# Rotating mask buffers built on the Vector engine, pointer-scalar operands, and a bias-fold job split into four parts

A Trainium2 kernel in raw Bass, reviewed for correctness before it was run.

## The reference

~~~python
import numpy as np
import jax
import jax.numpy as jnp
def _softmax(x, axis=-1):
    return jax.nn.softmax(x, axis=axis)
def _gelu(x):
    return jax.nn.gelu(x, approximate=True)
def _silu(x):
    return jax.nn.silu(x)
def _sigmoid(x):
    return jax.nn.sigmoid(x)
def _layernorm(x, axis=-1, eps=1e-05):
    m = jnp.mean(x, axis=axis, keepdims=True)
    v = jnp.var(x, axis=axis, keepdims=True)
    return (x - m) / jnp.sqrt(v + eps)
def _scatter_add(tgt, idx, src, axis=0):
    return tgt.at[idx].add(src)
def _segment_sum(src, seg, n):
    return jax.ops.segment_sum(src, seg, n)
kernel_name = 'mk_adj_seq_d2_adj_r2_1f9991'
def setup_inputs(seed: int=0):
    np.random.seed(seed)
    _w = jnp.asarray
    def _rec_inputs():
        import jax
        import jax.numpy as jnp
        _gk = jax.random.key(seed)
        x = 7.22e-05 + 1 * jax.random.normal(jax.random.fold_in(_gk, 1), (16, 512, 256), jnp.float32)
        _a = jax.random.bernoulli(jax.random.fold_in(_gk, 2), 0.0078125, (16, 512, 512))
        _a = jnp.logical_or(_a, jnp.swapaxes(_a, -1, -2))
        _a = jnp.logical_or(_a, jnp.eye(512, dtype=bool))
        adj = _a.astype(jnp.int32)
        return (x, adj)
    x, adj = _rec_inputs()
    def _L0_gnn_setup():
        import jax, jax.numpy as jnp
        import numpy as np
        B, N, E, FF, L = (8, 1024, 256, 128, 2)
        LN_EPS = 1e-05
        SCALE = float(np.sqrt(FF))
        def layer_norm(x, g, b):
            m = jnp.mean(x, axis=-1, keepdims=True)
            v = jnp.mean(jnp.square(x - m), axis=-1, keepdims=True)
            return (x - m) * jax.lax.rsqrt(v + LN_EPS) * g + b
        key = jax.random.key(seed)
        ks = jax.random.split(key, 9)
        s = 0.02
        node_fts = jax.random.normal(ks[0], (B, N, E), jnp.float32)
        rel_edges = jax.random.randint(ks[1], (B, N, N), 0, 2, jnp.int32)
        Wq = jax.random.normal(ks[2], (L, FF, E), jnp.float32) * s
        bq = jnp.zeros((L, FF), jnp.float32)
        Wk = jax.random.normal(ks[3], (L, FF, E), jnp.float32) * s
        bk = jnp.zeros((L, FF), jnp.float32)
        Wc = jax.random.normal(ks[4], (L, E, E), jnp.float32) * s
        ln_g = jnp.ones((L, E), jnp.float32)
        ln_b = jnp.zeros((L, E), jnp.float32)
        return {'node_fts': node_fts, 'rel_edges': rel_edges, 'Wq': Wq, 'bq': bq, 'Wk': Wk, 'bk': bk, 'Wc': Wc, 'ln_g': ln_g, 'ln_b': ln_b}
    _L0_gnn_all = _L0_gnn_setup()
    _L0_gnn_in = {k: v for k, v in _L0_gnn_all.items() if k in ('Wq', 'bq', 'Wk', 'bk', 'Wc', 'ln_g', 'ln_b')}
    del _L0_gnn_all
    def _L1_gnn_setup():
        import jax, jax.numpy as jnp
        import numpy as np
        B, N, D, H = (4, 1024, 256, 8)
        HD = D // H
        EPS = 1e-05
        key = jax.random.key(seed)
        ks = jax.random.split(key, 12)
        x = jax.random.normal(ks[0], (B, N, D), dtype=jnp.float32)
        adj = jax.random.randint(ks[1], (B, N, N), 0, 2, dtype=jnp.int32)
        adj = jnp.maximum(adj, jnp.eye(N, dtype=jnp.int32)[None, :, :])
        s = 1.0 / np.sqrt(D)
        Wq = jax.random.uniform(ks[2], (D, D), jnp.float32, -s, s)
        bq = jnp.zeros((D,), jnp.float32)
        Wk = jax.random.uniform(ks[3], (D, D), jnp.float32, -s, s)
        bk = jnp.zeros((D,), jnp.float32)
        Wv = jax.random.uniform(ks[4], (D, D), jnp.float32, -s, s)
        bv = jnp.zeros((D,), jnp.float32)
        Wo = jax.random.uniform(ks[5], (D, D), jnp.float32, -s, s)
        bo = jnp.zeros((D,), jnp.float32)
        gamma = jnp.ones((D,), jnp.float32)
        beta = jnp.zeros((D,), jnp.float32)
        return {'x': x, 'adj': adj, 'Wq': Wq, 'bq': bq, 'Wk': Wk, 'bk': bk, 'Wv': Wv, 'bv': bv, 'Wo': Wo, 'bo': bo, 'gamma': gamma, 'beta': beta}
    _L1_gnn_all = _L1_gnn_setup()
    _L1_gnn_in = {k: v for k, v in _L1_gnn_all.items() if k in ('Wq', 'bq', 'Wk', 'bk', 'Wv', 'bv', 'Wo', 'bo', 'gamma', 'beta')}
    del _L1_gnn_all
    return {'x': x, 'adj': adj, 'L0_gnn_Wq': _L0_gnn_in['Wq'], 'L0_gnn_bq': _L0_gnn_in['bq'], 'L0_gnn_Wk': _L0_gnn_in['Wk'], 'L0_gnn_bk': _L0_gnn_in['bk'], 'L0_gnn_Wc': _L0_gnn_in['Wc'], 'L0_gnn_ln_g': _L0_gnn_in['ln_g'], 'L0_gnn_ln_b': _L0_gnn_in['ln_b'], 'L1_gnn_Wq': _L1_gnn_in['Wq'], 'L1_gnn_bq': _L1_gnn_in['bq'], 'L1_gnn_Wk': _L1_gnn_in['Wk'], 'L1_gnn_bk': _L1_gnn_in['bk'], 'L1_gnn_Wv': _L1_gnn_in['Wv'], 'L1_gnn_bv': _L1_gnn_in['bv'], 'L1_gnn_Wo': _L1_gnn_in['Wo'], 'L1_gnn_bo': _L1_gnn_in['bo'], 'L1_gnn_gamma': _L1_gnn_in['gamma'], 'L1_gnn_beta': _L1_gnn_in['beta']}
def reference(x, adj, L0_gnn_Wq, L0_gnn_bq, L0_gnn_Wk, L0_gnn_bk, L0_gnn_Wc, L0_gnn_ln_g, L0_gnn_ln_b, L1_gnn_Wq, L1_gnn_bq, L1_gnn_Wk, L1_gnn_bk, L1_gnn_Wv, L1_gnn_bv, L1_gnn_Wo, L1_gnn_bo, L1_gnn_gamma, L1_gnn_beta):
    import jax
    import jax.numpy as jnp
    def _L0_gnn_ref(node_fts, rel_edges, Wq, bq, Wk, bk, Wc, ln_g, ln_b):
        import jax, jax.numpy as jnp
        import numpy as np
        B, N, E, FF, L = (8, 1024, 256, 128, 2)
        LN_EPS = 1e-05
        SCALE = float(np.sqrt(FF))
        def layer_norm(x, g, b):
            m = jnp.mean(x, axis=-1, keepdims=True)
            v = jnp.mean(jnp.square(x - m), axis=-1, keepdims=True)
            return (x - m) * jax.lax.rsqrt(v + LN_EPS) * g + b
        x = node_fts
        mask = rel_edges == 0
        for k in range(L):
            q = jnp.einsum('bnd,fd->bnf', x, Wq[k]) + bq[k]
            kk = jnp.einsum('bnd,fd->bnf', x, Wk[k]) + bk[k]
            scores = jnp.einsum('bof,bif->boi', q, kk) / SCALE
            scores = jnp.where(mask, -10000000000.0, scores)
            attn = jax.nn.softmax(scores, axis=2)
            attn = jnp.where(mask, 0.0, attn)
            ctx = jnp.einsum('boi,bid->bod', attn, x)
            ctx = jnp.einsum('bnd,ed->bne', ctx, Wc[k])
            x = layer_norm(x + ctx, ln_g[k], ln_b[k])
        return x
    def _L1_gnn_ref(x, adj, Wq, bq, Wk, bk, Wv, bv, Wo, bo, gamma, beta):
        import jax, jax.numpy as jnp
        import numpy as np
        B, N, D, H = (4, 1024, 256, 8)
        HD = D // H
        EPS = 1e-05
        b, n, d = x.shape
        scale = 1.0 / np.sqrt(HD).astype(np.float32)
        q = (x @ Wq + bq).reshape(b, n, H, HD)
        k = (x @ Wk + bk).reshape(b, n, H, HD)
        v = (x @ Wv + bv).reshape(b, n, H, HD)
        scores = jnp.einsum('bnhd,bmhd->bhnm', q, k) * scale
        mask = (adj == 0)[:, None, :, :]
        scores = jnp.where(mask, jnp.float32(-jnp.inf), scores)
        attn = jax.nn.softmax(scores, axis=-1)
        h = jnp.einsum('bhnm,bmhd->bnhd', attn, v).reshape(b, n, d)
        h = h @ Wo + bo
        y = h + x
        mu = jnp.mean(y, axis=-1, keepdims=True)
        var = jnp.mean(jnp.square(y - mu), axis=-1, keepdims=True)
        return (y - mu) * jax.lax.rsqrt(var + EPS) * gamma + beta
    x = _L0_gnn_ref(x, adj, L0_gnn_Wq, L0_gnn_bq, L0_gnn_Wk, L0_gnn_bk, L0_gnn_Wc, L0_gnn_ln_g, L0_gnn_ln_b)
    x = _L1_gnn_ref(x, adj, L1_gnn_Wq, L1_gnn_bq, L1_gnn_Wk, L1_gnn_bk, L1_gnn_Wv, L1_gnn_bv, L1_gnn_Wo, L1_gnn_bo, L1_gnn_gamma, L1_gnn_beta)
    return x
_drawn_inputs = setup_inputs
def setup_inputs(seed=0):
    import zlib
    import numpy as np
    out = dict(_drawn_inputs(seed))
    spreads = {'L0_gnn_bq': (0.0, 0.8),
     'L0_gnn_bk': (0.0, 0.8),
     'L0_gnn_ln_g': (1.0, 0.2),
     'L0_gnn_ln_b': (0.0, 0.1),
     'L1_gnn_bq': (0.0, 0.8),
     'L1_gnn_bk': (0.0, 0.8),
     'L1_gnn_bv': (0.0, 0.1),
     'L1_gnn_bo': (0.0, 0.1),
     'L1_gnn_gamma': (1.0, 0.2),
     'L1_gnn_beta': (0.0, 0.1)}
    factors = {'L0_gnn_Wq': 3.66, 'L0_gnn_Wk': 3.491}
    for name, (base, spread) in spreads.items():
        noise = np.random.default_rng([zlib.crc32(name.encode()), seed]).standard_normal(out[name].shape)
        drawn = base * np.exp(spread * noise) if base else spread * noise
        out[name] = jnp.asarray(drawn.astype(out[name].dtype))
    for name, factor in factors.items():
        out[name] = (out[name] * factor).astype(out[name].dtype)
    return out
~~~

## The kernel before

This version passed the check below.

Parts that the change does not touch are left out, as marked.

~~~python
from contextlib import ExitStack
import concourse.bass as bass
from concourse import mybir
P = 128
NB, N, D = 16, 512, 256
F = 128
H, HD = 8, 32
NT = N // P
DC = D // P
LN_EPS = 1e-5
L0_SCALE = float(F) ** -0.5 / 256
L1_SCALE = float(HD) ** -0.5 / 256
MASKED = -1e33
UP = 16.0
NONE_LEFT = 1e28
SUM_FLOOR = 0.5
LOOP_SLOTS = [("H", 3, "i"), ("H", 4, "i"), ("H", 5, "i"), ("L", 0, "i+2"), ("H", 6, "i"), ("H", 7, "i"),
              ("H", 0, "i+1"), ("H", 1, "i+1"), ("H", 2, "i+1"), ("L", 1, "i+2")]
LOOPS = NB - 2
LOOP_TILES = len(LOOP_SLOTS) * NT
TAIL_SLOTS = [("H", h, "i") for h in range(3, 8)] + [("H", h, "i+1") for h in range(8)]
AHEAD = 4
SBANKS = 3
LOOP_JOBS = [
# ... lines 25 to 43 left out
PRO_BLOCKS = [
    (3, [("L", 0, 0), ("L", 0, 1)],
     [("S", None, 0, 0), ("QK", (0, 1), 0, 0), ("XW", (2, 0), 0, 0)],
     [("D", None, 0, 0, (1,)),
      ("QK", (1, 2), 1, 0, (0, 0)),
      ("M", None, 1, 0, (0,)),
      ("N", None, 0, 0, (4,)),
      ("AV", (0, 1), 0, 0, (2, 2, 3, 3)),
      ("AV", (0, 2), 1, 0, (6, 7, 7, 7)),
      ("XW", (2, 0), 1, 0, (3, 4)),
      ("B", (1, 2), 0, 0, (5,)),
      ("W", None, 0, 1, (2, 2)),
      ("M", None, 1, 1, (0,)),
      ("N", None, 1, 0, (7,))]),
    (3, [("L", 1, 0)],
     [("QK", (2, 0), 0, 1), ("XW", (1, 2), 0, 1)],
     [("W", None, 0, 2, (0, 0)),
      ("AV", (0, 1), 0, 1, (2, 3, 3, 3)),
      ("N", None, 0, 1, (3,))]),
    (3, [("L", 1, 1)],
# ... lines 64 to 71 left out
TAIL_JOBS = [
# ... lines 73 to 82 left out
    ("R", None, "i+1", 0, (34,)),
    ("OG", (2, 0), "i+1", 0, (35, 37, 40)),
    ("R", None, "i+1", 1, (51,)),
    ("OG", (1, 2), "i+1", 1, (51, 51, 51)),
    ("WO", (0, 1), "i+1", 0, (51, 51)),
]
PRO_TILES = NT * sum(len(slots) for _, slots, _, _ in PRO_BLOCKS)
PARTS = {"AV": 4, "OG": 3, "R": 1, "N": 1, "S": 1, "B": 1, "D": 1, "M": 1}
DVE_TILES, LAST_DVE_TILES = (3,), (1, 3)
def graph_attention(nc, x, adj, l0, l1, out):
    fp32, fp16, bf16, i32 = mybir.dt.float32, mybir.dt.float16, mybir.dt.bfloat16, mybir.dt.int32
    ALU, ACT = mybir.AluOpType, mybir.ActivationFunctionType
    x_v = x.rearrange("b (t p) d -> b p t d", p=P)
    adj_v = adj.rearrange("b (t p) k -> b p t k", p=P)
    out_v = out.rearrange("b (t p) d -> b p t d", p=P)
    ctx = ExitStack()
    with ctx:
        def sb(name, shape, dt=fp32):
            return ctx.enter_context(nc.sbuf_tensor(name, shape, dt))
        def sem(name):
            return ctx.enter_context(nc.semaphore(name))
# ... lines 104 to 118 left out
        mean_64 = sb("mean_64", [P, P], fp16)
        bv1 = sb("bv1", [P, D])
        gain = sb("gain", [P, 3, D])
        shift = sb("shift", [P, 3, D])
        ident = sb("ident", [P, P])
        minus_half = sb("minus_half", [P, NT])
        x0 = sb("x0", [P, NT, D])
        x1 = sb("x1", [P, NT, D])
        x2 = sb("x2", [P, NT, D])
        adj_t = sb("adj_t", [P, NT // 2, N], i32)
        mask_a0 = sb("mask_a0", [P, NT, N], bf16)
        mask_a1 = sb("mask_a1", [P, NT, N], bf16)
        mask_h = sb("mask_h", [P, NT, N], bf16)
        xs = sb("xs", [P, 2, DC, NT, P], fp16)
        ys = sb("ys", [P, 2, DC, NT, P], fp16)
        xt = sb("xt", [P, 2, 2, DC, N], fp16)
        qt0 = sb("qt0", [P, 2, N], fp16)
        kt0 = sb("kt0", [P, 2, N], fp16)
        xw = sb("xw", [P, 2, NT, D], fp16)
# ... lines 138 to 158 left out
        moments = {s: sb(f"moments_{s}", [P, NT, 2]) for s in "LF"}
        minus_mean = {s: sb(f"minus_mean_{s}", [P, NT]) for s in "LF"}
        var_eps = {s: sb(f"var_eps_{s}", [P, NT]) for s in "LF"}
        rstd = {s: sb(f"rstd_{s}", [P, NT]) for s in "LF"}
        shift_wide = rb[:].rearrange("p (l c n) -> p l c n", l=2, c=DC)
        bo1 = ot[:, 1, 0:D]
        adj_spare = mask_h[:].rearrange("p t n -> p (t n)").bitcast(i32).rearrange("p (t n) -> p t n", t=2)
        adj_next = stack[:].rearrange("p h a n -> p (h a n)").bitcast(i32)[:, 0:NT * N] \
            .rearrange("p (t n) -> p t n", t=NT)
        raw_flat = pt_h[:].rearrange("p h t n -> p (h t n)")
        raw, at = {}, 0
        for name, width in (("wq0", 2 * DC * F), ("wk0", 2 * DC * F), ("wc0", 2 * DC * D),
                            ("wq1", DC * D), ("wk1", DC * D), ("wv1", DC * D)):
            raw[name] = raw_flat[:, at:at + width]
            at += width
        ps_s = [ctx.enter_context(nc.psum_tensor(f"ps_s{n}", [P, N], fp32)) for n in range(SBANKS)]
        ps_t = [ctx.enter_context(nc.psum_tensor(f"ps_t{n}", [P, NT, P], fp32)) for n in range(2)]
        ps_j = [ctx.enter_context(nc.psum_tensor(f"ps_j{n}", [P, N], fp32)) for n in range(3)]
        bounce = nc.dram_tensor("bounce", [DC, 4, HD, 4, N], fp16).ap()
        weights_in = sem("weights_in")
        ident_zero, ident_in, half_in = sem("ident_zero"), sem("ident_in"), sem("half_in")
        mean_in, bo_added, bx1_hi = sem("mean_in"), sem("bo_added"), sem("bx1_hi")
        pt_lo_ready, xw_hi = sem("pt_lo_ready"), sem("xw_hi")
        x_in, x1_in, adj_in, adj1_in = sem("x_in"), sem("x1_in"), sem("adj_in"), sem("adj1_in")
        mask0_ready, mask1_ready = sem("mask0_ready"), sem("mask1_ready")
        maskh_ready = [sem(f"maskh{r}_ready") for r in range(NT)]
        scores_done, masked, exps = sem("scores_done"), sem("masked"), sem("exps")
        transposed, copied_act, copied_dve = sem("transposed"), sem("copied_act"), sem("copied_dve")
        done = {j: sem(f"{j}_done") for j in
                ("QK", "AV", "XW", "Q", "K", "V", "O", "RB", "WO")}
        xs_hi, xs_ready, ys_hi, ys_ready = sem("xs_hi"), sem("xs_ready"), sem("ys_hi"), sem("ys_ready")
        xt_in, xt2_in = sem("xt_in"), sem("xt2_in")
        qk_hi, qk_ready, xw_ready, v_ready = sem("qk_hi"), sem("qk_ready"), sem("xw_ready"), sem("v_ready")
        weights0_in, weights1_in, wide_ready = sem("weights0_in"), sem("weights1_in"), sem("wide_ready")
        biases0_in, biases_in, bias0_ready = sem("biases0_in"), sem("biases_in"), sem("bias0_ready")
        bias_sums, bias_ready = sem("bias_sums"), sem("bias_ready")
        bias_added = sem("bias_added")
        scaled, weights_hi, weights_ready = sem("scaled"), sem("weights_hi"), sem("weights_ready")
# ... lines 197 to 214 left out
        FIRST = 2
# ... lines 216 to 218 left out
        N_BIASES_IN = 3
        N_WEIGHTS_IN = 2 + 2 * 3
        def slots_before(i):
            return sum(len(slots) for _, slots, _, _ in PRO_BLOCKS) + len(LOOP_SLOTS) * i
        LAST_SLOTS = slots_before(LOOPS) + len(TAIL_SLOTS) - H
        def nth(b, l):
            if isinstance(b, int) and b + l == 1:
                return 2 if l else 1
            return 2 * b + l
        def l_buffer(b, l):
            return 1 if isinstance(b, int) and (b, l) == (1, 0) else l
        def q_and_k(b, l):
# ... lines 231 to 235 left out
        def copied(q, r):
# ... lines 237 to 241 left out
            return copied_dve if by_dve(q, r) else copied_act, before + mine.index(r) + 1
        def scores_bank(pos):
            return pos % SBANKS if pos < LOOP_TILES - 1 else 1
        def scores_since(pos):
            return next(d for d in range(1, LOOP_TILES) if scores_bank((pos - d) % LOOP_TILES) == scores_bank(pos))
        def x_tile(b):
            return x2 if isinstance(b, int) and b == 1 else x0
        def x_loaded(b):
            if early(b, 2):
                return (x_in, 16) if b == 0 else (x1_in, 16)
            return x_in, 16 * b
        def adj_tile(b, h):
            if early(b, 2):
                return (adj_t[:], adj_spare)[h] if b == 0 else adj_next[:, 2 * h:2 * h + 2]
            return adj_t[:]
        def adj_loaded(b, h):
            if early(b, 2):
                return (adj_in, 32) if b == 0 else (adj1_in, 32)
            return adj_in, 16 * (2 * b + h - 1)
        def early(count, n):
            return isinstance(count, int) and count < n
        def settle(eng):
            eng.sem_inc(waits_passed, 1)
        def program(walk):
# ... lines 266 to 273 left out
            from_prologue = last
            def named(rows, i):
                graph_of = {"i": i, "i+1": i + 1, "i+2": i + 2}
                return [tuple(graph_of.get(v, v) if isinstance(v, str) else v for v in row) for row in rows]
# ... lines 278 to 287 left out
        class block:
            def __init__(self, q0, slots, pre=(), jobs=(), last=(), before=False, after=None, at=0, ahead=AHEAD, prev=None):
                self.q0, self.slots, self.before, self.after, self.at = q0, slots, before, after, at
                self.n, self.ahead, self.prev = len(slots) * NT, ahead, prev
                self.in_bank = dict(last)
                self.pre, self.jobs = [], {}
                for name, banks, b, l in pre:
                    self.pre += [(name, banks, b, l, half, self.occupy(name, banks, b, l, half))
                                 for half in range(PARTS.get(name, 2))]
                ordered = sorted((k, n, half) for n, row in enumerate(jobs) for half, k in enumerate(row[4]))
                for k, n, half in ordered:
                    name, banks, b, l, _ = jobs[n]
                    self.jobs.setdefault(k, []).append(
                        (name, banks, b, l, half, self.occupy(name, banks, b, l, half)))
            def occupy(self, name, banks, b, l, half):
                if banks is None:
                    return ()
                if name == "B":
                    before = sum((self.in_bank.get(bank, ()) for bank in banks), ())
                    self.in_bank.update({bank: ((name, b, l, 0),) for bank in banks})
                    return before
                side = half // 2 if name in ("AV", "OG") else half
                before = self.in_bank.get(banks[side], ())
                self.in_bank[banks[side]] = ((name, b, l, side),)
                return before
            def tile(self, k):
                s, r = k // NT, k % NT
# ... lines 315 to 333 left out
        PART_PAIRS = ((0, 0), (0, 1), (1, 0))
# ... lines 335 to 339 left out
        split_weights += [[
            (raw["wq1"], lambda a: wq1[:, a].rearrange("p c f -> p (c f)"), D),
            (raw["wk1"], lambda a: wk1[:, a].rearrange("p c f -> p (c f)"), D),
            (raw["wv1"], lambda a: wv1[:, a].rearrange("p c f -> p (c f)"), D),
        ]]
        blk = ctx.enter_context(nc.Block())
        @blk.sync
        def _(sp):
            def load_adj(b, h):
                if not early(b, 2):
                    sp.wait_ge(mask0_ready, 2 * b + h)
                    settle(sp)
                sp.dma_start(adj_tile(b, h), adj_v[b][:, 2 * h:2 * h + 2]).then_inc(adj_loaded(b, h)[0], 16)
            def load_raw(name, src, done_in):
                sp.dma_start(raw[name].rearrange("p (c e) -> p c e", c=DC),
                             src.rearrange("(c p) e -> p c e", p=P)).then_inc(done_in, 16)
            def load_layer(l, done_in):
                for name, src, width in (("wq0", l0["Wq"], F), ("wk0", l0["Wk"], F), ("wc0", l0["Wc"], D)):
                    sp.dma_start(raw[name][:, l * DC * width:(l + 1) * DC * width].rearrange("p (c f) -> p c f", c=DC),
                                 src[l].rearrange("(c p) f -> p c f", p=P)).then_inc(done_in, 16)
            def load_x(b):
                if not early(b, 2):
                    sp.wait_ge(y_ready["L"], 2 * nth(0 if early(b, 3) else b - 1, 0) + 2)
                    settle(sp)
                sp.dma_start(x_tile(b)[:], x_v[b]).then_inc(x_loaded(b)[0], 16)
            def turn_x(b, l):
                L = nth(b, l)
# ... lines 367 to 383 left out
            def turn_x2(b):
                sp.wait_ge(ys_ready, nth(b, 1) + 1)
                settle(sp)
                if not early(b, 1):
                    sp.wait_ge(done["V"], 2 * b)
                    settle(sp)
                    sp.wait_ge(done["K"], DC * b)
                    settle(sp)
                sp.dma_start_transpose(xt2[:].rearrange("p a c (t n) -> p (a c t) n", n=P),
                                       ys[:].rearrange("p a c t k -> p (a c t k)")).then_inc(xt2_in, 16)
            def copy_mask1(b):
                if not early(b, 1):
                    for r in range(NT):
                        sp.wait_ge(maskh_ready[r], 16 * b)
                        settle(sp)
                sp.wait_ge(mask0_ready, 2 * (b + 1))
                settle(sp)
                sp.dma_start(mask_a1[:], mask_a0[:]).then_inc(mask1_ready, 16)
            def copy_maskh(b, tiles, each, rows=range(NT)):
                for r in rows:
                    sp.wait_ge(masked, tiles + each * (r + 1))
                    settle(sp)
                    sp.wait_ge(mask1_ready, 16 * (b + 1))
                    settle(sp)
                    sp.dma_start(mask_h[:, r], mask_a1[:, r]).then_inc(maskh_ready[r], 16)
            def stack_parts(c, b, tiles):
                for side, j in enumerate("QK"):
                    sp.wait_ge(hi_ready[j], DC * b + c + 1)
                    settle(sp)
                    sp.wait_ge(lo_ready[j], DC * b + c + 1)
                    settle(sp)
                    sp.dma_start(bounce[c].rearrange("g d a n -> (g d) a n")[:, 2 * side:2 * side + 2],
                                 parts[:, c, 2 * side:2 * side + 2]).then_inc(bounced[side][c], 16)
                if not early(tiles, 1):
                    sp.wait_ge(scores_done, tiles)
                    settle(sp)
                for side in range(2):
# ... lines 421 to 434 left out
            for dst, src in ((gain_c[:].rearrange("p l c -> p (l c)"), l0["g_c"]),
                             (shift_c[:].rearrange("p l c -> p (l c)"), l0["b_c"])):
                sp.dma_start(dst, src).then_inc(weights1_in, 16)
            load_layer(1, weights1_in)
            for name, src in (("wq1", l1["Wq"]), ("wk1", l1["Wk"]), ("wv1", l1["Wv"])):
                load_raw(name, src, weights1_in)
            turn_x(1, 0)
            for dst, src in ((bq1, l1["bq"]), (bk1, l1["bk"])):
                sp.dma_start(dst[:], src).then_inc(biases_in, 16)
            sp.dma_start(bv1[:], l1["bv"].partition_broadcast(P)).then_inc(biases_in, 16)
            copy_mask1(0)
            load_adj(1, 0)
            load_adj(1, 1)
            sp.dma_start(wo1[:], l1["Wo"].rearrange("(c p) e -> p c e", p=P)).then_inc(weights_in, 16)
            sp.dma_start(bo1, l1["bo"].partition_broadcast(P)).then_inc(weights_in, 16)
            for n, (g, s) in enumerate(((l0["g"][0], l0["b"][0]), (l0["g"][1], l0["b"][1]), (l1["g"], l1["b"]))):
                sp.dma_start(gain[:, n], g.partition_broadcast(P)).then_inc(weights_in, 16)
                sp.dma_start(shift[:, n], s.partition_broadcast(P)).then_inc(weights_in, 16)
            copy_maskh(0, NT, 0)
            turn_x(0, 1)
            load_x(2)
            turn_x(1, 1)
            sp.wait_ge(masked, 3 * NT)
            settle(sp)
            copy_mask1(1)
            turn_x2(0)
            stack_parts(0, 0, 0)
            stack_parts(1, 0, 0)
            for i in range(LOOPS - 1):
                q0 = slots_before(i)
                load_adj(i + 2, 0)
                turn_x(i + 2, 0)
                load_adj(i + 2, 1)
                turn_x2(i + 1)
                stack_parts(0, i + 1, (q0 + 1) * NT)
                load_x(i + 3)
                copy_maskh(i + 1, (q0 + 5) * NT, 1)
                turn_x(i + 2, 1)
                copy_mask1(i + 2)
                stack_parts(1, i + 1, (q0 + 6) * NT)
            i, q0 = LOOPS - 1, slots_before(LOOPS - 1)
            load_adj(i + 2, 0)
            turn_x(i + 2, 0)
            load_adj(i + 2, 1)
            turn_x2(i + 1)
            stack_parts(0, i + 1, (q0 + 1) * NT)
            copy_maskh(i + 1, (q0 + 5) * NT, 1)
            turn_x(i + 2, 1)
            copy_mask1(i + 2)
            stack_parts(1, i + 1, (q0 + 6) * NT)
            q0 = slots_before(LOOPS)
            turn_x2(LOOPS + 1)
            stack_parts(0, LOOPS + 1, (q0 + 1) * NT)
            copy_maskh(LOOPS + 1, (q0 + 4) * NT, 1)
            stack_parts(1, LOOPS + 1, (q0 + 5) * NT)
            for t in range(NT):
                sp.wait_ge(last_rows, t + 1)
                sp.dma_start(out_v[NB - 1][:, t], y_f[:, t]).then_inc(last_stored, 16)
            sp.wait_ge(last_stored, 16 * NT)
        @blk.gpsimd
        def _(pool):
            pool.memset(ident[:], 1.0).then_inc(ident_zero, 1)
            pool.memset(minus_half[:], -0.5).then_inc(half_in, 1)
            pool.memset(mean_64[:], 1.0 / 64).then_inc(mean_in, 1)
            pool.wait_ge(ident_zero, 1)
            pool.affine_select(out=ident[:], in_=ident[:], compare_op=ALU.is_equal, fill=0.0, base=0,
                               pattern=[[-1, P]], channel_multiplier=1).then_inc(ident_in, 1)
            def rstd_of(s, c):
                pool.wait_ge(moments_ready[s], c + 1)
                pool.tensor_tensor(rstd[s][:], var_eps[s][:], minus_half[:], ALU.pow).then_inc(rstd_ready[s], 1)
            def gain_and_shift(s, c, y, norm, dst):
                g = gain[:, norm:norm + 1, :].to_broadcast([P, NT, D])
                h = shift[:, norm:norm + 1, :].to_broadcast([P, NT, D])
                pool.tensor_tensor(dst[:], y[:], g, ALU.mult).then_inc(gained[s], 1)
                pool.wait_ge(gained[s], c + 1)
                pool.tensor_tensor(dst[:], dst[:], h, ALU.add).then_inc(ln_done[s], 1)
# ... lines 511 to 544 left out
            def residual(b):
                pool.wait_ge(ln_done["L"], 2 * NB if isinstance(b, int) and b == NB - 1 else 2 * b + 3)
                settle(pool)
                pool.tensor_copy(y_f[:], x2[:]).then_inc(xres_ready, 1)
# ... lines 549 to 593 left out
        def _(pe):
            def bank(index, occupants):
                for name, b, l, half in occupants:
                    if name == "B":
# ... lines 598 to 612 left out
                return ps_j[index]
            def scores(q, r, kind, n, b, pos):
                n_tile = NT * q + r
                dst = ps_s[scores_bank(pos)][:]
                since = scores_since(pos)
                if not early(n_tile, since):
                    pe.wait_ge(masked, n_tile - since + 1)
                if kind == "L":
                    if r == 0:
# ... lines 622 to 632 left out
            def split_product(dst, lhs, rhs, chunks=DC, more=False):
# ... lines 634 to 637 left out
                return last
            def transposes(q, r, kind, n, b, pos, before_last):
                pe.wait_ge(exps, NT * q + r + 1)
                if before_last is not None and before_last[2] == "L":
# ... lines 642 to 648 left out
            def job(name, banks, b, l, half, before, blk_):
                L = nth(b, l)
                if name == "B":
                    wide, sums = (ps_j[bank][:] for bank in banks)
                    def shift_through(n, w, c0, shift_n):
                        for c in range(DC):
                            last = pe.matmul(sums[:, n:n + 1], w(c)[:, c0:c0 + P],
                                             shift_c[:, shift_n, c:c + 1], start=c == 0, stop=c == DC - 1)
                        return last
                    bank(banks[0], before)
                    pe.wait_ge(weights1_in, 16 * N_WEIGHTS1_IN)
                    pe.wait_ge(wide_ready, 1)
                    for n, w in enumerate((raw["wc0"][:, DC * D:], raw["wv1"])):
                        for c in range(DC):
                            pe.matmul(wide[:, n * D:(n + 1) * D], shift_wide[:, n, c],
                                      w[:, c * D:(c + 1) * D], start=c == 0, stop=c == DC - 1)
                    for n, raw_n in enumerate(("wq0", "wk0")):
                        shift_through(n, lambda c: raw[raw_n][:, (DC + c) * F:(DC + c + 1) * F], 0, 0)
                    for n, raw_n in enumerate(("wq1", "wk1")):
                        for g in range(DC):
                            last = shift_through(2 + 2 * n + g, lambda c: raw[raw_n][:, c * D:(c + 1) * D], g * P, 1)
                    last.then_inc(bias_sums, 1)
                if name == "QK":
                    pe.wait_ge(xt_in, 16 * (L + 1))
                    if early(b, 2) and half == 0:
                        pe.wait_ge(weights_ready, l + 1)
                    out_bank = bank(banks[half], before)
                    w = (wq0, wk0)[half]
                    last = split_product(out_bank[:], lambda a, c: w[:, a, l, c], lambda a, c: xt[:, l_buffer(b, l), a, c])
                    last.then_inc(done["QK"], 1)
                if name == "AV":
                    r = half
                    pe.wait_ge(pt_lo_ready, NT * L + r + 1)
# ... lines 682 to 685 left out
                    last = split_product(out_bank[:, at:at + D], lambda a, t: pt_l[:, a, t, r * P:(r + 1) * P],
                                         lambda a, t: xw[:, a, t], NT)
                    last.then_inc(done["AV"], 1)
                if name == "XW":
                    pe.wait_ge(xt_in, 16 * (L + 1))
# ... lines 691 to 750 left out
            def walk(b_):
                for j in b_.pre:
                    job(*j, b_)
                for k in range(b_.n):
# ... lines 755 to 759 left out
                    transposes(*b_.tile(k), b_.tile(k - 2))
# ... lines 761 to 769 left out
        def _(act):
            def exp(q, r, kind, n, b, pos):
                tile = NT * q + r
                act.wait_ge(masked, tile + 1)
                if not early(tile, 4):
                    act.wait_ge(transposed, tile - 3)
                nm, total = (nm_l, sum_l) if kind == "L" else (nm_h, sum_h)
                n = l_buffer(b, n) if kind == "L" else n
                act.activation(probs[:, r], masked_s[:, r], ACT.Exp, bias=nm[:, n, r:r + 1], scale=-1.0,
                               accum_out=total[:, n, r:r + 1]).then_inc(exps, 1)
            def copy_tile(q, r, kind, n, b, pos):
                act.wait_ge(transposed, NT * q + r + 1)
                dst = (pt_l[:, 0] if kind == "L" else pt_h[:, n % 4])[:, :, r * P:(r + 1) * P]
                act.activation(dst, ps_t[r % 2][:], ACT.Copy).then_inc(copied_act, 1)
            def job(name, banks, b, l, half, before, blk_):
                L = nth(b, l)
                if name == "S":
                    act.wait_ge(weights0_in, 16 * N_WEIGHTS0_IN)
                    for full, part, _ in split_weights[0]:
                        act.activation(part(0), full, ACT.Copy, scale=UP).then_inc(weights_hi, 1)
                    act.wait_ge(bias0_ready, 1)
                if name == "W" and half == 0:
# ... lines 792 to 806 left out
                if name == "QK":
                    act.wait_ge(done["QK"], 2 * L + half + 1)
                    dst, bias = q_and_k(b, l)[half], (bq0, bk0)[half]
                    if early(b, 1) and l == 1:
                        act.wait_ge(bias_ready, 1)
                    act.activation(dst[:, 0], bank, ACT.Identity, bias=bias[:, l:l + 1]).then_inc(qk_hi, 1)
                if name == "XW":
                    act.wait_ge(done["XW"], 2 * L + half + 1)
# ... lines 815 to 824 left out
                if name == "OG" and half == 2:
                    g = l
                    act.wait_ge(done["RB"], FIRST + 2 * b + g + 1)
                    act.wait_ge(ot_ready, FIRST + 2 * b + g)
                    act.activation(rb[:], ps_j[banks[1]][:], ACT.Copy).then_inc(rb_ready, 1)
            def walk(b_):
                for j in b_.pre:
# ... lines 832 to 838 left out
            def copy_now(b_, k):
                t = b_.tile(k)
# ... lines 841 to 845 left out
        def _(dve):
            def mask(q, r, kind, n, b, pos):
                tile = NT * q + r
                dve.wait_ge(scores_done, tile + 1)
                if not early(tile, 4):
                    dve.wait_ge(exps, tile - 3)
                if kind == "L":
                    if r == 0:
                        dve.wait_ge(*((mask1_ready, 16 * (b + 1)) if n else (mask0_ready, 2 * (b + 1))))
                    m, nm, n, scale = (mask_a0, mask_a1)[n], nm_l, l_buffer(b, n), L0_SCALE
                else:
                    if n == 0:
                        dve.wait_ge(maskh_ready[r], 16 * (b + 1))
                    m, nm, scale = mask_h, nm_h, L1_SCALE
                settle(dve)
                dve.tensor_tensor_reduce(out=masked_s[:, r], in0=ps_s[scores_bank(pos)][:], in1=m[:, r], scale=-scale,
                                         scalar=NONE_LEFT, op0=ALU.add, op1=ALU.min,
                                         accum_out=nm[:, n, r:r + 1]).then_inc(masked, 1)
            def copy_tile(q, r, kind, n, b, pos):
                dve.wait_ge(transposed, NT * q + r + 1)
                dst = (pt_l[:, 0] if kind == "L" else pt_h[:, n % 4])[:, :, r * P:(r + 1) * P]
                dve.tensor_copy(dst, ps_t[r % 2][:]).then_inc(copied_dve, 1)
            def low_tile(q, r, kind, n, b, pos):
                dve.wait_ge(transposed, NT * q + r + 1)
                dve.wait_ge(*copied(q, r))
# ... lines 871 to 889 left out
            def low_weights(n):
                for m, (full, part, width) in enumerate(split_weights[n]):
                    if n == 0:
                        dve.wait_ge(weights_hi, m + 1)
                        last = dve.scalar_tensor_tensor(part(1), full, UP, part(0), ALU.mult, ALU.subtract)
                    else:
                        for c in range(DC):
                            at = slice(c * width, (c + 1) * width)
                            dve.wait_ge(weights_hi, 3 + (3 * (n - 1) + m) * DC + c + 1)
                            last = dve.scalar_tensor_tensor(part(1)[:, at], full[:, at], gain_up[:, n - 1, c:c + 1],
                                                            part(0)[:, at], ALU.mult, ALU.subtract)
                last.then_inc(weights_ready, 1)
            def make_mask(b, h):
                if h == 0 and not early(b, 1):
                    dve.wait_ge(mask1_ready, 16 * b)
                if early(b, 2) and b == 1:
                    dve.wait_ge(masked, NT)
                dve.wait_ge(*adj_loaded(b, h))
                settle(dve)
                dve.tensor_scalar(mask_a0[:, 2 * h:2 * h + 2], adj_tile(b, h), 0.0, MASKED, ALU.is_equal,
                                  ALU.mult).then_inc(mask0_ready, 1)
            def job(name, banks, b, l, half, before, blk_):
                L = nth(b, l)
                if name == "S":
                    dve.wait_ge(xs_hi, 1)
                    dve.tensor_tensor(xs[:, 1], x0[:].rearrange("p t (c k) -> p c t k", c=DC), xs[:, 0], ALU.subtract)\
                        .then_inc(xs_ready, 1)
                    dve.wait_ge(biases0_in, 16 * N_BIASES0_IN)
                    dve.tensor_scalar(bq0[:, 0:1], bq0[:, 0:1], UP, None, ALU.mult)
                    dve.tensor_scalar(bk0[:, 0:1], bk0[:, 0:1], UP, None, ALU.mult).then_inc(bias0_ready, 1)
                    low_weights(0)
                    make_mask(0, 0)
                    make_mask(0, 1)
                if name == "D":
                    dve.wait_ge(weights1_in, 16 * N_WEIGHTS1_IN)
                    dve.tensor_scalar(gain_up[:], gain_c[:], UP, None, ALU.mult).then_inc(scaled, 1)
                    dve.tensor_copy(shift_wide, shift_c[:].unsqueeze(3).to_broadcast([P, 2, DC, P]))\
                        .then_inc(wide_ready, 1)
                if name == "B":
                    dve.wait_ge(biases_in, 16 * N_BIASES_IN)
                    dve.wait_ge(bias_sums, 1)
                    wide, sums = (ps_j[bank][:] for bank in banks)
                    dve.tensor_tensor(bq0[:, 1:2], bq0[:, 1:2], sums[:, 0:1], ALU.add)
                    dve.tensor_tensor(bk0[:, 1:2], bk0[:, 1:2], sums[:, 1:2], ALU.add)
                    dve.tensor_tensor(bq1[:], bq1[:], sums[:, 2:4], ALU.add)
                    dve.tensor_tensor(bk1[:], bk1[:], sums[:, 4:6], ALU.add).then_inc(bias_added, 1)
                    dve.wait_ge(bias_added, 1)
                    for bias in (bq0[:, 1:2], bk0[:, 1:2], bq1[:], bk1[:]):
                        dve.tensor_scalar(bias, bias, UP, None, ALU.mult)
                    dve.tensor_scalar(bx1[:], wide[:, 0:D], UP, None, ALU.mult).then_inc(bx1_hi, 1)
                    dve.wait_ge(bx1_hi, 1)
                    lower = slice(P // 2, P)
                    dve.scalar_tensor_tensor(bx1[lower], wide[lower, 0:D], UP, bx1[lower], ALU.mult, ALU.subtract)
                    dve.tensor_tensor(bv1[:], bv1[:], wide[:, D:2 * D], ALU.add).then_inc(bias_ready, 1)
                if name == "W" and half == 1:
                    dve.wait_ge(scaled, 1)
# ... lines 946 to 957 left out
                if name == "R":
                    g = l
                    G = 2 * b + g
# ... lines 961 to 967 left out
                if name == "QK":
                    dve.wait_ge(qk_hi, 2 * L + half + 1)
                    dst, bias = q_and_k(b, l)[half], (bq0, bk0)[half]
                    dve.scalar_tensor_tensor(dst[:, 1], bank, bias[:, l:l + 1], dst[:, 0],
                                             ALU.add, ALU.subtract).then_inc(qk_ready, 1)
                if name == "XW":
                    dve.wait_ge(xw_hi, 2 * L + half + 1)
                    dve.scalar_tensor_tensor(xw[:, 1, nts], two, 1 / UP, xw[:, 0, nts], ALU.mult,
                                             ALU.subtract).then_inc(xw_ready, 1)
                if name == "AV" and half % 2 == 1:
                    if half == 1:
                        dve.wait_ge(done["AV"], NT * L + 2)
                        dve.wait_ge(exps, NT * (blk_.slot_of("L", l, b) + 1))
                        dve.tensor_scalar(some_l[:], sum_l[:, l_buffer(b, l)], SUM_FLOOR, None, ALU.max).then_inc(some_ready, 1)
                        dve.wait_ge(some_ready, L + 1)
                        dve.reciprocal(r_l[:], some_l[:]).then_inc(r_l_ready, 1)
                        dve.wait_ge(r_l_ready, L + 1)
                        if not early(L, 1):
                            dve.wait_ge(gained["L"], L)
                        if l == 0:
                            dve.wait_ge(*x_loaded(b))
                        else:
                            dve.wait_ge(ln_done["L"], nth(b, 0) + 1)
                    dve.wait_ge(done["AV"], NT * L + half + 1)
                    src = x1 if l else x_tile(b)
                    for t in range(2):
# ... lines 994 to 1010 left out
                if name == "OG" and half == 2:
                    g = l
                    dve.wait_ge(done["O"], 2 * (2 * b + g + 1))
                    dve.wait_ge(rb_ready, FIRST + 2 * b + g + 1)
                    dve.tensor_tensor(ot[:, g], ps_j[banks[0]][:], rb[:], ALU.mult).then_inc(ot_ready, 1)
                if name == "WO":
                    dve.wait_ge(done["WO"], 2 * b + half + 1)
# ... lines 1018 to 1020 left out
            def walk(b_):
                for j in b_.pre:
                    job(*j, b_)
                for k in range(b_.n):
                    for t in b_.tiles_at(k, b_.ahead - 1):
                        mask(*t)
                    t = b_.tile(k)
                    if by_dve(*t[:2]):
                        copy_tile(*t)
                    if t[2] == "L":
                        low_tile(*t)
                    for j in b_.late_jobs(k):
                        job(*j, b_)
            dve.sem_inc(y_ready["F"], FIRST)
            dve.sem_inc(ot_ready, FIRST)
            program(walk)
            dve.wait_ge(weights_in, 16 * N_WEIGHTS_IN)
            dve.wait_ge(moments_ready["F"], NB)
            for t in range(NT):
                dve.scalar_tensor_tensor(y_f[:, t], y_f[:, t], minus_mean["F"][:, t:t + 1], gain[:, 2],
                                         ALU.add, ALU.mult).then_inc(normed["F"], 1)
            dve.wait_ge(rstd_ready["F"], NB)
            for t in range(NT):
                dve.wait_ge(normed["F"], NB - 1 + t + 1)
                dve.scalar_tensor_tensor(y_f[:, t], y_f[:, t], rstd["F"][:, t:t + 1], shift[:, 2],
                                         ALU.mult, ALU.add).then_inc(last_rows, 1)
def kernel(**inputs):
    import numpy as _np
# ... lines 1049 to 1053 left out
    def dram(name, a):
        a = _np.ascontiguousarray(a)
        arrays[name] = a
        return nc.dram_tensor(name, a.shape, _mybir.dt.from_np(a.dtype), kind="ExternalInput").ap()
# ... lines 1058 to 1084 left out
    out = nc.dram_tensor("out_dram", arrays["x_dram"].shape, _mybir.dt.float32, kind="ExternalOutput").ap()
# ... lines 1086 to 1089 left out
~~~

## The change

The change keeps each graph's adjacency mask in one of three rotating buffers, `masks[b % 3]`, from its construction until its last head. The DMA copies from `mask_a0` to `mask_a1` to `mask_h`, and their five semaphores, are no longer needed. The prologue's bias job "B" becomes four parts, with the narrow shift products first and the wide ones last. The constants for the mask and for the softmax-sum floor move into small SBUF columns that GpSimd fills once.

~~~diff
--- before.py
+++ after.py
@@ -50,9 +50,9 @@
       ("N", None, 0, 0, (4,)),
       ("AV", (0, 1), 0, 0, (2, 2, 3, 3)),
       ("AV", (0, 2), 1, 0, (6, 7, 7, 7)),
       ("XW", (2, 0), 1, 0, (3, 4)),
-      ("B", (1, 2), 0, 0, (5,)),
+      ("B", (1, 2), 0, 0, (5, 5, 5, 5)),
       ("W", None, 0, 1, (2, 2)),
       ("M", None, 1, 1, (0,)),
       ("N", None, 1, 0, (7,))]),
     (3, [("L", 1, 0)],
@@ -86,9 +86,9 @@
     ("OG", (1, 2), "i+1", 1, (51, 51, 51)),
     ("WO", (0, 1), "i+1", 0, (51, 51)),
 ]
 PRO_TILES = NT * sum(len(slots) for _, slots, _, _ in PRO_BLOCKS)
-PARTS = {"AV": 4, "OG": 3, "R": 1, "N": 1, "S": 1, "B": 1, "D": 1, "M": 1}
+PARTS = {"AV": 4, "OG": 3, "R": 1, "N": 1, "S": 1, "B": 4, "D": 1, "M": 1}
 DVE_TILES, LAST_DVE_TILES = (3,), (1, 3)
 def graph_attention(nc, x, adj, l0, l1, out):
     fp32, fp16, bf16, i32 = mybir.dt.float32, mybir.dt.float16, mybir.dt.bfloat16, mybir.dt.int32
     ALU, ACT = mybir.AluOpType, mybir.ActivationFunctionType
@@ -121,15 +121,15 @@
         gain = sb("gain", [P, 3, D])
         shift = sb("shift", [P, 3, D])
         ident = sb("ident", [P, P])
         minus_half = sb("minus_half", [P, NT])
+        sum_floor = sb("sum_floor", [P, 1])
+        mask_scalars = sb("mask_scalars", [P, 2])
         x0 = sb("x0", [P, NT, D])
         x1 = sb("x1", [P, NT, D])
         x2 = sb("x2", [P, NT, D])
         adj_t = sb("adj_t", [P, NT // 2, N], i32)
-        mask_a0 = sb("mask_a0", [P, NT, N], bf16)
-        mask_a1 = sb("mask_a1", [P, NT, N], bf16)
-        mask_h = sb("mask_h", [P, NT, N], bf16)
+        masks = [sb(f"mask{n}", [P, NT, N], bf16) for n in range(3)]
         xs = sb("xs", [P, 2, DC, NT, P], fp16)
         ys = sb("ys", [P, 2, DC, NT, P], fp16)
         xt = sb("xt", [P, 2, 2, DC, N], fp16)
         qt0 = sb("qt0", [P, 2, N], fp16)
@@ -161,9 +161,9 @@
         var_eps = {s: sb(f"var_eps_{s}", [P, NT]) for s in "LF"}
         rstd = {s: sb(f"rstd_{s}", [P, NT]) for s in "LF"}
         shift_wide = rb[:].rearrange("p (l c n) -> p l c n", l=2, c=DC)
         bo1 = ot[:, 1, 0:D]
-        adj_spare = mask_h[:].rearrange("p t n -> p (t n)").bitcast(i32).rearrange("p (t n) -> p t n", t=2)
+        adj_spare = masks[2][:].rearrange("p t n -> p (t n)").bitcast(i32).rearrange("p (t n) -> p t n", t=2)
         adj_next = stack[:].rearrange("p h a n -> p (h a n)").bitcast(i32)[:, 0:NT * N] \
             .rearrange("p (t n) -> p t n", t=NT)
         raw_flat = pt_h[:].rearrange("p h t n -> p (h t n)")
         raw, at = {}, 0
@@ -176,13 +176,13 @@
         ps_j = [ctx.enter_context(nc.psum_tensor(f"ps_j{n}", [P, N], fp32)) for n in range(3)]
         bounce = nc.dram_tensor("bounce", [DC, 4, HD, 4, N], fp16).ap()
         weights_in = sem("weights_in")
         ident_zero, ident_in, half_in = sem("ident_zero"), sem("ident_in"), sem("half_in")
+        floor_in = sem("floor_in")
         mean_in, bo_added, bx1_hi = sem("mean_in"), sem("bo_added"), sem("bx1_hi")
         pt_lo_ready, xw_hi = sem("pt_lo_ready"), sem("xw_hi")
         x_in, x1_in, adj_in, adj1_in = sem("x_in"), sem("x1_in"), sem("adj_in"), sem("adj1_in")
-        mask0_ready, mask1_ready = sem("mask0_ready"), sem("mask1_ready")
-        maskh_ready = [sem(f"maskh{r}_ready") for r in range(NT)]
+        mask_ready = sem("mask_ready")
         scores_done, masked, exps = sem("scores_done"), sem("masked"), sem("exps")
         transposed, copied_act, copied_dve = sem("transposed"), sem("copied_act"), sem("copied_dve")
         done = {j: sem(f"{j}_done") for j in
                 ("QK", "AV", "XW", "Q", "K", "V", "O", "RB", "WO")}
@@ -301,8 +301,10 @@
                         (name, banks, b, l, half, self.occupy(name, banks, b, l, half)))
             def occupy(self, name, banks, b, l, half):
                 if banks is None:
                     return ()
+                if name == "B" and half > 0:
+                    return ()
                 if name == "B":
                     before = sum((self.in_bank.get(bank, ()) for bank in banks), ())
                     self.in_bank.update({bank: ((name, b, l, 0),) for bank in banks})
                     return before
@@ -346,9 +348,9 @@
         @blk.sync
         def _(sp):
             def load_adj(b, h):
                 if not early(b, 2):
-                    sp.wait_ge(mask0_ready, 2 * b + h)
+                    sp.wait_ge(mask_ready, 2 * b + h)
                     settle(sp)
                 sp.dma_start(adj_tile(b, h), adj_v[b][:, 2 * h:2 * h + 2]).then_inc(adj_loaded(b, h)[0], 16)
             def load_raw(name, src, done_in):
                 sp.dma_start(raw[name].rearrange("p (c e) -> p c e", c=DC),
@@ -390,23 +392,8 @@
                     sp.wait_ge(done["K"], DC * b)
                     settle(sp)
                 sp.dma_start_transpose(xt2[:].rearrange("p a c (t n) -> p (a c t) n", n=P),
                                        ys[:].rearrange("p a c t k -> p (a c t k)")).then_inc(xt2_in, 16)
-            def copy_mask1(b):
-                if not early(b, 1):
-                    for r in range(NT):
-                        sp.wait_ge(maskh_ready[r], 16 * b)
-                        settle(sp)
-                sp.wait_ge(mask0_ready, 2 * (b + 1))
-                settle(sp)
-                sp.dma_start(mask_a1[:], mask_a0[:]).then_inc(mask1_ready, 16)
-            def copy_maskh(b, tiles, each, rows=range(NT)):
-                for r in rows:
-                    sp.wait_ge(masked, tiles + each * (r + 1))
-                    settle(sp)
-                    sp.wait_ge(mask1_ready, 16 * (b + 1))
-                    settle(sp)
-                    sp.dma_start(mask_h[:, r], mask_a1[:, r]).then_inc(maskh_ready[r], 16)
             def stack_parts(c, b, tiles):
                 for side, j in enumerate("QK"):
                     sp.wait_ge(hi_ready[j], DC * b + c + 1)
                     settle(sp)
@@ -441,23 +428,18 @@
             turn_x(1, 0)
             for dst, src in ((bq1, l1["bq"]), (bk1, l1["bk"])):
                 sp.dma_start(dst[:], src).then_inc(biases_in, 16)
             sp.dma_start(bv1[:], l1["bv"].partition_broadcast(P)).then_inc(biases_in, 16)
-            copy_mask1(0)
             load_adj(1, 0)
             load_adj(1, 1)
             sp.dma_start(wo1[:], l1["Wo"].rearrange("(c p) e -> p c e", p=P)).then_inc(weights_in, 16)
             sp.dma_start(bo1, l1["bo"].partition_broadcast(P)).then_inc(weights_in, 16)
             for n, (g, s) in enumerate(((l0["g"][0], l0["b"][0]), (l0["g"][1], l0["b"][1]), (l1["g"], l1["b"]))):
                 sp.dma_start(gain[:, n], g.partition_broadcast(P)).then_inc(weights_in, 16)
                 sp.dma_start(shift[:, n], s.partition_broadcast(P)).then_inc(weights_in, 16)
-            copy_maskh(0, NT, 0)
             turn_x(0, 1)
             load_x(2)
             turn_x(1, 1)
-            sp.wait_ge(masked, 3 * NT)
-            settle(sp)
-            copy_mask1(1)
             turn_x2(0)
             stack_parts(0, 0, 0)
             stack_parts(1, 0, 0)
             for i in range(LOOPS - 1):
@@ -467,26 +449,21 @@
                 load_adj(i + 2, 1)
                 turn_x2(i + 1)
                 stack_parts(0, i + 1, (q0 + 1) * NT)
                 load_x(i + 3)
-                copy_maskh(i + 1, (q0 + 5) * NT, 1)
                 turn_x(i + 2, 1)
-                copy_mask1(i + 2)
                 stack_parts(1, i + 1, (q0 + 6) * NT)
             i, q0 = LOOPS - 1, slots_before(LOOPS - 1)
             load_adj(i + 2, 0)
             turn_x(i + 2, 0)
             load_adj(i + 2, 1)
             turn_x2(i + 1)
             stack_parts(0, i + 1, (q0 + 1) * NT)
-            copy_maskh(i + 1, (q0 + 5) * NT, 1)
             turn_x(i + 2, 1)
-            copy_mask1(i + 2)
             stack_parts(1, i + 1, (q0 + 6) * NT)
             q0 = slots_before(LOOPS)
             turn_x2(LOOPS + 1)
             stack_parts(0, LOOPS + 1, (q0 + 1) * NT)
-            copy_maskh(LOOPS + 1, (q0 + 4) * NT, 1)
             stack_parts(1, LOOPS + 1, (q0 + 5) * NT)
             for t in range(NT):
                 sp.wait_ge(last_rows, t + 1)
                 sp.dma_start(out_v[NB - 1][:, t], y_f[:, t]).then_inc(last_stored, 16)
@@ -494,8 +471,11 @@
         @blk.gpsimd
         def _(pool):
             pool.memset(ident[:], 1.0).then_inc(ident_zero, 1)
             pool.memset(minus_half[:], -0.5).then_inc(half_in, 1)
+            pool.memset(sum_floor[:], SUM_FLOOR).then_inc(floor_in, 1)
+            pool.memset(mask_scalars[:, 0:1], 0.0).then_inc(floor_in, 1)
+            pool.memset(mask_scalars[:, 1:2], MASKED).then_inc(floor_in, 1)
             pool.memset(mean_64[:], 1.0 / 64).then_inc(mean_in, 1)
             pool.wait_ge(ident_zero, 1)
             pool.affine_select(out=ident[:], in_=ident[:], compare_op=ALU.is_equal, fill=0.0, base=0,
                                pattern=[[-1, P]], channel_multiplier=1).then_inc(ident_in, 1)
@@ -654,21 +634,24 @@
                         for c in range(DC):
                             last = pe.matmul(sums[:, n:n + 1], w(c)[:, c0:c0 + P],
                                              shift_c[:, shift_n, c:c + 1], start=c == 0, stop=c == DC - 1)
                         return last
-                    bank(banks[0], before)
-                    pe.wait_ge(weights1_in, 16 * N_WEIGHTS1_IN)
-                    pe.wait_ge(wide_ready, 1)
-                    for n, w in enumerate((raw["wc0"][:, DC * D:], raw["wv1"])):
-                        for c in range(DC):
-                            pe.matmul(wide[:, n * D:(n + 1) * D], shift_wide[:, n, c],
-                                      w[:, c * D:(c + 1) * D], start=c == 0, stop=c == DC - 1)
-                    for n, raw_n in enumerate(("wq0", "wk0")):
-                        shift_through(n, lambda c: raw[raw_n][:, (DC + c) * F:(DC + c + 1) * F], 0, 0)
-                    for n, raw_n in enumerate(("wq1", "wk1")):
+                    if half == 0:
+                        bank(banks[0], before)
+                        pe.wait_ge(weights1_in, 16 * N_WEIGHTS1_IN)
+                        pe.wait_ge(wide_ready, 1)
+                        for n, raw_n in enumerate(("wq0", "wk0")):
+                            shift_through(n, lambda c: raw[raw_n][:, (DC + c) * F:(DC + c + 1) * F], 0, 0)
+                    elif half < 3:
+                        n, raw_n = half - 1, ("wq1", "wk1")[half - 1]
                         for g in range(DC):
-                            last = shift_through(2 + 2 * n + g, lambda c: raw[raw_n][:, c * D:(c + 1) * D], g * P, 1)
-                    last.then_inc(bias_sums, 1)
+                            shift_through(2 + 2 * n + g, lambda c: raw[raw_n][:, c * D:(c + 1) * D], g * P, 1)
+                    else:
+                        for n, w in enumerate((raw["wc0"][:, DC * D:], raw["wv1"])):
+                            for c in range(DC):
+                                last = pe.matmul(wide[:, n * D:(n + 1) * D], shift_wide[:, n, c],
+                                                 w[:, c * D:(c + 1) * D], start=c == 0, stop=c == DC - 1)
+                        last.then_inc(bias_sums, 1)
                 if name == "QK":
                     pe.wait_ge(xt_in, 16 * (L + 1))
                     if early(b, 2) and half == 0:
                         pe.wait_ge(weights_ready, l + 1)
@@ -849,17 +832,15 @@
                 dve.wait_ge(scores_done, tile + 1)
                 if not early(tile, 4):
                     dve.wait_ge(exps, tile - 3)
                 if kind == "L":
-                    if r == 0:
-                        dve.wait_ge(*((mask1_ready, 16 * (b + 1)) if n else (mask0_ready, 2 * (b + 1))))
-                    m, nm, n, scale = (mask_a0, mask_a1)[n], nm_l, l_buffer(b, n), L0_SCALE
+                    if n == 0 and r == 0:
+                        dve.wait_ge(mask_ready, 2 * (b + 1))
+                    nm, n, scale = nm_l, l_buffer(b, n), L0_SCALE
                 else:
-                    if n == 0:
-                        dve.wait_ge(maskh_ready[r], 16 * (b + 1))
-                    m, nm, scale = mask_h, nm_h, L1_SCALE
+                    nm, scale = nm_h, L1_SCALE
                 settle(dve)
-                dve.tensor_tensor_reduce(out=masked_s[:, r], in0=ps_s[scores_bank(pos)][:], in1=m[:, r], scale=-scale,
+                dve.tensor_tensor_reduce(out=masked_s[:, r], in0=ps_s[scores_bank(pos)][:], in1=masks[b % 3][:, r], scale=-scale,
                                          scalar=NONE_LEFT, op0=ALU.add, op1=ALU.min,
                                          accum_out=nm[:, n, r:r + 1]).then_inc(masked, 1)
             def copy_tile(q, r, kind, n, b, pos):
                 dve.wait_ge(transposed, NT * q + r + 1)
@@ -899,16 +880,12 @@
                             last = dve.scalar_tensor_tensor(part(1)[:, at], full[:, at], gain_up[:, n - 1, c:c + 1],
                                                             part(0)[:, at], ALU.mult, ALU.subtract)
                 last.then_inc(weights_ready, 1)
             def make_mask(b, h):
-                if h == 0 and not early(b, 1):
-                    dve.wait_ge(mask1_ready, 16 * b)
-                if early(b, 2) and b == 1:
-                    dve.wait_ge(masked, NT)
                 dve.wait_ge(*adj_loaded(b, h))
                 settle(dve)
-                dve.tensor_scalar(mask_a0[:, 2 * h:2 * h + 2], adj_tile(b, h), 0.0, MASKED, ALU.is_equal,
-                                  ALU.mult).then_inc(mask0_ready, 1)
+                dve.tensor_scalar(masks[b % 3][:, 2 * h:2 * h + 2], adj_tile(b, h), mask_scalars[:, 0:1], mask_scalars[:, 1:2], ALU.is_equal,
+                                  ALU.mult).then_inc(mask_ready, 1)
             def job(name, banks, b, l, half, before, blk_):
                 L = nth(b, l)
                 if name == "S":
                     dve.wait_ge(xs_hi, 1)
@@ -924,9 +901,9 @@
                     dve.wait_ge(weights1_in, 16 * N_WEIGHTS1_IN)
                     dve.tensor_scalar(gain_up[:], gain_c[:], UP, None, ALU.mult).then_inc(scaled, 1)
                     dve.tensor_copy(shift_wide, shift_c[:].unsqueeze(3).to_broadcast([P, 2, DC, P]))\
                         .then_inc(wide_ready, 1)
-                if name == "B":
+                if name == "B" and half == 3:
                     dve.wait_ge(biases_in, 16 * N_BIASES_IN)
                     dve.wait_ge(bias_sums, 1)
                     wide, sums = (ps_j[bank][:] for bank in banks)
                     dve.tensor_tensor(bq0[:, 1:2], bq0[:, 1:2], sums[:, 0:1], ALU.add)
@@ -977,9 +954,9 @@
                 if name == "AV" and half % 2 == 1:
                     if half == 1:
                         dve.wait_ge(done["AV"], NT * L + 2)
                         dve.wait_ge(exps, NT * (blk_.slot_of("L", l, b) + 1))
-                        dve.tensor_scalar(some_l[:], sum_l[:, l_buffer(b, l)], SUM_FLOOR, None, ALU.max).then_inc(some_ready, 1)
+                        dve.tensor_scalar(some_l[:], sum_l[:, l_buffer(b, l)], sum_floor[:], None, ALU.max).then_inc(some_ready, 1)
                         dve.wait_ge(some_ready, L + 1)
                         dve.reciprocal(r_l[:], some_l[:]).then_inc(r_l_ready, 1)
                         dve.wait_ge(r_l_ready, L + 1)
                         if not early(L, 1):
@@ -1032,8 +1009,9 @@
                     for j in b_.late_jobs(k):
                         job(*j, b_)
             dve.sem_inc(y_ready["F"], FIRST)
             dve.sem_inc(ot_ready, FIRST)
+            dve.wait_ge(floor_in, 3)
             program(walk)
             dve.wait_ge(weights_in, 16 * N_WEIGHTS_IN)
             dve.wait_ge(moments_ready["F"], NB)
             for t in range(NT):
~~~

## The check

The check is the build for the chip, then a run in the instruction-level simulator with its race detector on. The run must end, and the outputs must be finite and agree with the reference within bounds. The ways it can end:

A. it passes
B. a data race: two accesses to the same memory (SBUF, PSUM or DRAM) that nothing orders, a PSUM bank conflict among them
C. a semaphore race: a wait that different increments can meet, or an increment or clear that is not ordered with a wait and can change what the wait sees
D. deadlock or hang: instructions wait on each other for ever, whether the build finds the cycle, the simulator stops, or the run times out
E. NaN or inf turns up in an output or on the way
F. wrong values: finite, but they differ from the reference by more than the check allows
G. a read of memory that was never written or still holds another tile's data, or an access out of bounds
H. the build refuses the kernel: no space, an operand or instruction that the hardware rules do not allow, or a check of the builder such as low-precision accumulation
I. the chip stops the program with an error

## The review, before the run

**Mask lifetime.** `make_mask` writes `masks[b % 3]` and `mask` reads it, both on the Vector engine. Loop trip i reads graph i (H 3 to 7), graph i+1 (H 0 to 2) and graph i+2 (L 0 and L 1), so three graphs are live and there are three buffers. The mask for i+2 overwrites that of graph i-1. Its last read is H 7 in slot 5 of trip i-1, with sixteen tiles after it in that trip. `dve.wait_ge(exps, tile - 3)` runs for every tile of the loop, and each exp waited for `masked`, so that read is known complete. The tail needs only graphs 14 and 15.

**Mask read after write.** The only wait left is `dve.wait_ge(mask_ready, 2 * (b + 1))` at L 0, row 0. Two increments per graph, all from one engine in order, make 2(b+1) exact. Every later read of that mask follows this wait on the same engine. In the prologue both M jobs for graph 1 sit at k=0. The old `mask0_ready` wait for tile 4 already required them there.

**Aliases.**
- `adj_spare` is now `masks[2]`: 4096 bytes per partition either way. `make_mask(0, 1)` reads it and graph 2 overwrites it in trip 0. Tile 0's wait for `mask_ready` 2 separates them.
- `adj_next` lies in `stack`. The removed `copy_mask1(1)` used to make SP wait for count 4 before `stack_parts(0, 0, 0)`, which has no scores wait of its own. SP still waits for `ys_ready` 3 and `hi_ready`/`lo_ready`. These come from layer 1 of graph 0, behind the Vector engine's wait for `mask_ready` 4 at tile 4. The order survives.

**SP running further ahead.** This deserves the least trust.
- `stack_parts(1, i+1, ...)` writes `bounce[1]` before its `scores_done` wait. The removed `copy_maskh` used to show that H 7 of graph i had been masked.
- A remaining link is `hi_ready`. The Q/K jobs of graph i+1 need `xt2` for i+1. H 4 of graph i is slot 1 and its scores run ahead, so TensorE should have passed its wait for the previous stack load by then. That wait and the job table are not shown.
- `turn_x(i+2, 1)` may be issued earlier but needs layer 0 of graph i+2. In the prologue (1,0), (0,1) and (1,1) share xt buffer 1, so its reuse waits should keep their `xt_in` increments apart.
- `load_adj` keeps the same counts under the new semaphore, 2b+h. `load_x` is unchanged.

**Job B.** `PARTS["B"]` is 4 and the row lists four 5s, so all parts run at k=5 in order. `occupy` returns the predecessors of both banks at part 0 and nothing afterwards, and `bank(banks[0], before)` runs only there. Columns 0, 1, then 2, 3, then 4, 5 of `sums` are written as before, each group closed before the next starts. `bias_sums` gets its single increment after the last `wide` matmul. The Vector side runs once, at `half == 3`. An unguarded "B" branch on ScalarE would now run four times; none is visible, and all of job B's shown work is on TensorE and VectorE.

**Pointer scalars.** `mask_scalars` and `sum_floor` are fp32 `[P, 1]` operands. The Trainium skill's "VectorE: DVE Perf Modes" page allows such operands and asks two of them in one instruction to share a dtype, which holds. Three GpSimd memsets each raise `floor_in`, and `dve.wait_ge(floor_in, 3)` precedes `program(walk)`. The values equal the old immediates. Use on a `[P, 2, N]` input adds a small build or simulator risk.

**Build.** `masks[b % 3]` needs an integer `b`. SP iterates with Python `range`, which suggests unrolled code everywhere, though the `isinstance(b, int)` tests leave some doubt because the body of `program` is hidden. Twelve bytes of SBUF are added and four semaphores are saved.

**Deadlock and numerics.** Waits were only removed, except `floor_in`, whose memsets wait on nothing. Mask values are unchanged.

Chances: A 81%, B 6%, C 2%, D 2%, E 1%, F 2%, G 1%, H 5%, I 0%.

Forecast: A

## The result

The version passed the check. It also gave the right result on a Trainium2 chip.

## Why

The check ended without a report from the race detector and the values agreed, so the check found no removed wait that was still needed. Where the lines are printed, the reason can be traced.

**Rotating masks.** In trip i the mask for graph i+2 goes into `masks[b % 3]`, the buffer of graph i-1. That graph's last read is H 7, slot 5 of trip i-1. On SP, trip i-1 ends with `stack_parts(1, i + 1, (q0 + 6) * NT)`, which in that trip waits until all scores through slot 5 are done. Only after it does SP issue `load_adj(i + 2, 0)` of trip i. `make_mask` waits for that load with `dve.wait_ge(*adj_loaded(b, h))`, so it cannot start before the last H 7 scores exist.

Completion of the reads comes from `dve.wait_ge(exps, tile - 3)`: each exp first waits for `masked`, so the wait of the fourth tile after H 7's last one proves that read complete, if that tile stands before the M job. The exact place of the M jobs in the loop is in lines left out. With two buffers instead of three, graph i+2 would share a buffer with graph i while H 6 and H 7 of graph i were still to be read (not run).

**Mask ready before use.** `dve.wait_ge(mask_ready, 2 * (b + 1))` stands at row 0 of layer 0. Each graph gives two increments, all from the Vector engine in order. Later reads of the same mask follow that wait on the same engine. A threshold of 2b would let tile 4, the first of graph 1, start before its own mask was known complete (not run).

**Aliased staging.** `adj_spare` is `masks[2]`. `make_mask(0, 1)` reads it, tile 0 waits for count 2, and graph 2 writes it later. Had it been `masks[0]`, `make_mask(0, 0)` would have overwritten adjacency rows still to be read (not run).

`adj_next` lies in `stack`. The removed `copy_mask1(1)` held SP until count 4. Now `turn_x2(0)` waits for `ys_ready` 3, since `nth(0, 1)` is 2. That stands for layer 1 of graph 0, whose tiles 8 to 11 come behind the Vector engine's wait for count 4 at tile 4.

**Job B.** All four parts carry k = 5 and jobs are sorted by `(k, n, half)`, so they stay in order. Each column of `sums` and each half of `wide` closes its group before the next opens in that bank. The Trainium skill's "PSUM — Partial Sum Buffer" page says a group's first matmul clears the accumulate bits of the bank and not the data, so finished columns survive.

`bias_sums` rises once, after the last matmul of part 3. Without `half == 3` on the Vector side, the bias additions and the `UP` scaling would run four times and give wrong biases (not run).

**Scalars.** Three memsets raise `floor_in`, and `dve.wait_ge(floor_in, 3)` precedes `program(walk)`. The fp32 columns hold the same values as the old immediates. A wait for 1 would not by itself prove that `mask_scalars` had been written (not run).

**Not settled.** `stack_parts` writes `bounce[c]` before its `scores_done` wait. Before `stack_parts(1, i + 1, ...)` the deleted `copy_maskh` used to bring SP past H 7 of the earlier graph. What now orders the reuse of `bounce[1]`, probably `hi_ready` through TensorE and, in the loop trips except the last one, the `y_ready["L"]` wait of `load_x(i + 3)`, which stands for slot 3 and so for H 4 before it, passes through lines left out. The race detector reported nothing there, which does not show which line gives the order. No run isolates any single part of the change.

## On a chip

The version also gave the right result on a Trainium2 chip, but no repeated runs are shown, so other DMA timings are untested. The point to watch is the rewriting of `bounce`: the Trainium skill's "DMA: Bandwidth & Descriptors" page says that two DMAs on one queue are not ordered by the queue, so only the semaphore chain protects it. That chain is partly in lines left out.

## The review in hindsight

The forecast of A was right. The deciding step was to look, for each deleted DMA copy, at the ordering its waits had given to other buffers. The review did this for `adj_next` in `stack`, closing it with `ys_ready` 3 and the count-4 wait at tile 4, and for `bounce[1]`, which it rightly left as least trusted.

One step was thinner than the printed code allowed. "The mask for i+2 overwrites that of graph i-1" was followed by a count of sixteen later tiles, which assumes that `make_mask` for i+2 runs in trip i. The loop's job table is left out, but SP's order nearly shows it. `load_adj(i + 2, 0)` follows the previous trip's `stack_parts(1, ...)`, whose `scores_done` threshold `(q0 + 6) * NT` covers H 7 of graph i-1. Quoting that line would have tied the start of the overwrite to a semaphore that follows H 7's scores; that threshold alone does not show the reads complete.



## What to carry to other kernels

When copies between buffers are replaced by rotation, count the graphs live in one trip, then find the semaphore that proves the oldest buffer's last read before the new write. When a copy is deleted, list every buffer that its waits protected by holding back the issuing engine, aliases and DRAM staging included, and find a remaining wait for each. When a job is split into parts, check on every engine that side effects which must happen once are guarded by the part number.
